# A change to a kernel

A Trainium2 kernel in Tile. Each change is traced through the code before it is run; then its result is given, and at the end why.

## The inputs

From the reference program:

~~~python
kernel_name = 'mk_decoder_preln_d1_seqx_r4_d495e4'
~~~

The reference program's inputs, by name, type and shape:

~~~text
x: float32 [2, 1024, 256]
ctx_1024: float32 [2, 154, 256]
fside_Bx16xSxS2_0: float32 [2, 16, 1024, 154]
mask_Bx16xSxS2_bk1: bool [2, 16, 1024, 154]
L0_attn_w_qkv: float32 [256, 768]
L0_attn_w_out: float32 [512, 256]
L0_attn_alpha: float32 [16]
L0_attn_beta: float32 [16]
L0_xattn_Wq: float32 [256, 1024]
L0_xattn_bq: float32 [1024]
L0_xattn_Wk: float32 [256, 1024]
L0_xattn_bk: float32 [1024]
L0_xattn_Wv: float32 [256, 1024]
L0_xattn_bv: float32 [1024]
L0_xattn_Wo: float32 [1024, 256]
L0_xattn_bo: float32 [256]
L0_ffn_gate_w: float32 [8, 256]
L0_ffn_gate_b: float32 [8]
L0_ffn_w1: float32 [8, 256, 352]
L0_ffn_b1: float32 [8, 352]
L0_ffn_w3: float32 [8, 256, 352]
L0_ffn_b3: float32 [8, 352]
L0_ffn_w2: float32 [8, 352, 256]
L0_ffn_b2: float32 [8, 256]
L0_ffn_sw1: float32 [256, 352]
L0_ffn_sb1: float32 [352]
L0_ffn_sw3: float32 [256, 352]
L0_ffn_sb3: float32 [352]
L0_ffn_sw2: float32 [352, 256]
L0_ffn_sb2: float32 [256]
~~~

## The kernel

This version passes the check below. Parts that the changes do not touch are left out, as marked.

~~~python
from contextlib import ExitStack
import concourse.bass as bass
import concourse.tile as tile
from concourse import mybir
from concourse.masks import make_identity
from concourse._compat import with_exitstack
F32 = mybir.dt.float32
U8 = mybir.dt.uint8
I32 = mybir.dt.int32
AF = mybir.ActivationFunctionType
ALU = mybir.AluOpType
AX = mybir.AxisListType
P = 128
BLK = 512
TPB = BLK // P
LN_EPS = 1e-5
DEN_EPS = 1e-6
MASKED = 2.0**64
FLOOR = 2.0**60
@with_exitstack
def tile_decoder_layer(
    ctx: ExitStack,
# ... lines 23 to 50 left out
):
    nc = tc.nc
    B, T, D = x.shape
    H, SK = fside.shape[1], fside.shape[3]
    E, _, HID = w1.shape
    DK = Wq.shape[1] // H
    ND = D // P
    NBB = T // BLK
    NBLK = B * NBB
    NO = Wq.shape[1] // P
    HG = 4
    KR = SK - P
    HP = 64
    NR = 2 * H
    HCH = [(c * P, min(P, HID - c * P)) for c in range((HID + P - 1) // P)]
    NHC = len(HCH)
    NTOK = B * T
    NB = 2 * NTOK // P + E - 1
    REG = NTOK + 1
    PSUM = bass.MemoryType.PSUM
    const = ctx.enter_context(tc.tile_pool(name="const", bufs=1))
    resid = ctx.enter_context(tc.tile_pool(name="resid", bufs=1))
    small = ctx.enter_context(tc.tile_pool(name="small", bufs=3))
    xnp = ctx.enter_context(tc.tile_pool(name="xn", bufs=2))
    rwp = ctx.enter_context(tc.tile_pool(name="rw", bufs=1))
    xctx = ExitStack()
    xconst = xctx.enter_context(tc.tile_pool(name="xconst", bufs=1))
    ps_mm = ctx.enter_context(tc.tile_pool(name="ps_mm", bufs=3, space=PSUM))
    ps_tp = ctx.enter_context(tc.tile_pool(name="ps_tp", bufs=1, space=PSUM))
    ps_sc = ctx.enter_context(tc.tile_pool(name="ps_sc", bufs=2, space=PSUM))
    turns = [-(10**6)]
    def mm_tile():
        turns[0] += 1
        if turns[0] > 0 and turns[0] % 4 == 0:
            return tp_tile()
        return ps_mm.tile([P, 512], F32, tag="mm", name="mm")
    def tp_tile():
        return ps_tp.tile([P, 512], F32, tag="tp", name="tp")
    def sc_tile():
        return ps_sc.tile([P, 2, 512], F32, tag="sc", name="sc")
    ident = const.tile([P, P], F32, tag="ident", name="ident")
    make_identity(nc, ident)
    xr = [resid.tile([P, TPB, D], F32, tag=f"xr{i}", name=f"xr{i}") for i in range(NBLK)]
    def load_x(blk, parts=1):
        b, r = divmod(blk, NBB)
        n = TPB // parts
        for i in range(parts):
            q0 = r * BLK + i * n * P
            nc.sync.dma_start(
                out=xr[blk][:, i * n : (i + 1) * n, :],
                in_=x[b, q0 : q0 + n * P, :].rearrange("(t p) d -> p t d", p=P),
            )
    ab = const.tile([2 * H, 1], F32, tag="ab", name="ab")
    nc.scalar.dma_start(out=ab, in_=alpha_beta)
    load_x(0, 2)
    Wq_sb = xconst.tile([P, ND, NO * P], F32, tag="Wq", name="Wq_sb")
    bq_sb = const.tile([P, NO], F32, tag="bq", name="bq_sb")
    bk_sb = const.tile([P, NO], F32, tag="bk", name="bk_sb")
    bv_sb = const.tile([P, NO], F32, tag="bv", name="bv_sb")
    bo_bc = const.tile([P, D], F32, tag="bo", name="bo_bc")
    iota_f = const.tile([P, NB], F32, tag="iota_f", name="iota_f")
    part_f = const.tile([P, 1], F32, tag="part_f", name="part_f")
    U_sb = const.tile([P, P], F32, tag="U", name="U_sb")
    ones_sb = const.tile([P, P], F32, tag="ones", name="ones_sb")
    gT_sb = const.tile([P, ND, E], F32, tag="gT", name="gT_sb")
    gb_bc = const.tile([P, E], F32, tag="gb", name="gb_bc")
    b1_sb = const.tile([P, NHC, E + 1], F32, tag="b1", name="b1_sb")
    b3_sb = const.tile([P, NHC, E + 1], F32, tag="b3", name="b3_sb")
    kT = xconst.tile([P, NO, B * SK], F32, tag="kT", name="kT")
    v_sb = xconst.tile([P, B, H * DK], F32, tag="v", name="v_sb")
    vr_sb = xconst.tile([P, B, H * DK], F32, tag="vr", name="vr_sb")
# ... lines 122 to 127 left out
    keep = const.tile([P, E * TPB], F32, tag="keep", name="keep")
    keep2 = const.tile([P, E * 2], F32, tag="keep2", name="keep2")
# ... lines 130 to 132 left out
    part_i = const.tile([P, 1], I32, tag="part_i", name="part_i")
    nc.gpsimd.iota(part_i, pattern=[[0, 1]], base=0, channel_multiplier=1)
    nc.vector.tensor_copy(part_f, part_i)
    iota_i = const.tile([P, NB], I32, tag="iota_i", name="iota_i")
    nc.gpsimd.iota(iota_i, pattern=[[1, NB]], base=0, channel_multiplier=0)
    nc.vector.tensor_copy(iota_f, iota_i)
    tok2 = const.tile([P, NTOK // P], F32, tag="tok2", name="tok2")
# ... lines 140 to 144 left out
    halves = const.tile([P, E], F32, tag="halves", name="halves")
    nc.vector.tensor_scalar_mul(halves, iota_f[:, :E], 0.5)
    DX = D + 2 + E
    x_tab = tc.dram_tile([E * REG, DX], F32, name="x_tab")
    y_tab = tc.dram_tile([2 * NTOK + P, D], F32, name="y_tab")
    half = const.tile([P, 1], F32, tag="half", name="half")
    nc.gpsimd.memset(half, -0.5)
    rank = const.tile([P, E], F32, tag="rank", name="rank")
    for e in range(E):
        nc.gpsimd.memset(rank[:, e : e + 1], float(E - e))
    def first_norm(lnT):
        src = xr[0]
        st = small.tile([P, TPB, 6], F32, tag="st", name="st")
        mv = small.tile([P, TPB, 2], F32, tag="mv", name="mv")
        rstd = small.tile([P, TPB], F32, tag="rstd", name="rstd")
        nmr = small.tile([P, TPB], F32, tag="nmr", name="nmr")
        xn = xnp.tile([P, TPB, DX], F32, tag="xn", name="xn")
        for h in range(2):
            some = slice(2 * h, 2 * h + 2)
            for t in (2 * h, 2 * h + 1):
                nc.vector.bn_stats(st[:, t, :], src[:, t, :])
                nc.vector.bn_aggr(mv[:, t, :], st[:, t, :])
            nc.gpsimd.tensor_scalar(rstd[:, some], mv[:, some, 1], LN_EPS, None, ALU.add)
            nc.gpsimd.tensor_tensor(
                rstd[:, some], rstd[:, some], half[:, 0:1].to_broadcast([P, 2]), ALU.pow
            )
        for t in range(TPB):
# ... lines 172 to 201 left out
    def layernorm_early(blk, lnT):
        src = xr[blk]
        st = small.tile([P, TPB, 6], F32, tag="st", name="st")
        mv = small.tile([P, TPB, 2], F32, tag="mv", name="mv")
        rstd = small.tile([P, TPB], F32, tag="rstd", name="rstd")
        nmr = small.tile([P, TPB], F32, tag="nmr", name="nmr")
# ... lines 208 to 217 left out
        xn = xnp.tile([P, TPB, DX], F32, tag="xn", name="xn")
# ... lines 219 to 232 left out
    def layernorm(blk, lnT, xn, t0=0, nt=TPB):
        src = xr[blk]
        tiles = range(t0, t0 + nt)
        st = small.tile([P, TPB, 6], F32, tag="st", name="st")
        mv = small.tile([P, TPB, 2], F32, tag="mv", name="mv")
# ... lines 238 to 242 left out
        rstd = small.tile([P, TPB], F32, tag="rstd", name="rstd")
        some = slice(t0, t0 + nt)
        nc.gpsimd.tensor_scalar(rstd[:, some], mv[:, some, 1], LN_EPS, None, ALU.add)
        nc.gpsimd.tensor_tensor(
            rstd[:, some], rstd[:, some], half[:, 0:1].to_broadcast([P, nt]), ALU.pow
        )
        yield
# ... lines 250 to 268 left out
    def ln_tiles(blk):
        return (
            resid.tile([P, ND, BLK], F32, tag=f"lnT{blk}", name=f"lnT{blk}"),
            xnp.tile([P, TPB, DX], F32, tag="xn", name="xn"),
        )
    def lnT_tile(blk):
        return resid.tile([P, ND, BLK], F32, tag=f"lnT{blk}", name=f"lnT{blk}")
    lnTq = {}
    kw = xctx.enter_context(tc.tile_pool(name="kw", bufs=1))
    bctx = ExitStack()
    def pool(name, bufs, **kw_):
        return bctx.enter_context(
            tc.tile_pool(name=name, bufs=bufs, reuse_waits="tile", **kw_)
        )
# ... lines 283 to 287 left out
    lp = linear.enter_context(tc.tile_pool(name="lp", bufs=2, side="right"))
    weights = ExitStack()
    wk = weights.enter_context(tc.tile_pool(name="wk", bufs=1, side="right"))
    wqkv_sb = kw.tile([P, ND, 3 * D], F32, tag="wqkv", name="wqkv_sb")
    ctxT_sb = wk.tile([P, ND, B * SK], F32, tag="ctxT", name="ctxT_sb")
    Wk_sb = wk.tile([P, ND, NO * P], F32, tag="Wk", name="Wk_sb")
    Wv_sb = wk.tile([P, ND, H * DK], F32, tag="Wv", name="Wv_sb")
# ... lines 295 to 304 left out
    wout_sb = kw.tile([P, 2 * ND, D], F32, tag="wout", name="wout_sb")
    nc.sync.dma_start(out=wout_sb, in_=w_out.rearrange("(c p) o -> p c o", p=P))
    for blk in range(2, NBLK):
# ... lines 308 to 317 left out
    HD = D // H
    NX = 2 * ND
    TG = P // NR
    TQ = BLK // TG
    sel = kw.tile([P, NX, NR], F32, tag="sel", name="sel")
    selT = kw.tile([P, NX * P], F32, tag="selT", name="selT")
    decay = kw.tile([P, NX], F32, tag="decay", name="decay")
    def rows_of(j):
        return slice(j * NR, (j + 1) * NR)
    def make_selT(j):
        st = selT[rows_of(j), :]
        nc.gpsimd.memset(st, 1.0)
        nc.gpsimd.affine_select(
            out=st, in_=st, compare_op=ALU.is_ge, fill=0.0, base=0,
            pattern=[[1, NX * P]], channel_multiplier=-HD,
        )
        nc.gpsimd.affine_select(
            out=st, in_=st, compare_op=ALU.is_ge, fill=0.0, base=HD - 1,
            pattern=[[-1, NX * P]], channel_multiplier=HD,
        )
    def make_sel():
        nc.gpsimd.memset(sel, 1.0)
        nc.gpsimd.affine_select(
            out=sel, in_=sel, compare_op=ALU.is_ge, fill=0.0, base=0,
            pattern=[[P, NX], [-HD, NR]], channel_multiplier=1,
        )
        nc.gpsimd.affine_select(
            out=sel, in_=sel, compare_op=ALU.is_ge, fill=0.0, base=HD - 1,
            pattern=[[-P, NX], [HD, NR]], channel_multiplier=-1,
        )
# ... lines 348 to 360 left out
    ctx2 = wk.tile([P, ND, B, KR], F32, tag="ctx2", name="ctx2")
    v2 = wk.tile([B * KR, H * DK], F32, tag="v2", name="v2")
    nbk = wk.tile([P, NO], F32, tag="nbk", name="nbk")
    def prepare_kv():
        nc.gpsimd.tensor_scalar(nbk, bk_sb, -1.0 / (MASKED * float(DK) ** 0.5), None, ALU.mult)
        yield
        for b in range(B):
            nc.gpsimd.tensor_copy(ctx2[:, :, b, :], ctxT_sb[:, :, b * SK + P : (b + 1) * SK])
        nc.gpsimd.memset(vr_sb, 0.0)
    def keys(o):
        ps = mm_tile()
        for c in range(ND):
            nc.tensor.matmul(
                ps[:, : B * SK], lhsT=Wk_sb[:, c, o * P : (o + 1) * P],
                rhs=ctxT_sb[:, c, :], start=(c == 0), stop=(c == ND - 1),
            )
        return lambda: nc.scalar.activation(
            kT[:, o, :], ps[:, : B * SK], AF.Identity, bias=nbk[:, o : o + 1],
            scale=-1.0 / (MASKED * float(DK) ** 0.5),
        )
    def vals(b, n0):
        ps = mm_tile()
        for c in range(ND):
            nc.tensor.matmul(
                ps, lhsT=ctxT_sb[:, c, b * SK : b * SK + P],
                rhs=Wv_sb[:, c, n0 : n0 + 512],
                start=(c == 0), stop=(c == ND - 1),
            )
        nc.scalar.copy(v_sb[:, b, n0 : n0 + 512], ps)
# ... lines 390 to 407 left out
    def bias_rows():
        b_rows = wk.tile([E + 1, 2 * HID], F32, tag="brow", name="b_rows")
        for i, bt in enumerate((b1_sb, b3_sb)):
            tp = mm_tile()
            for c, (h0, hn) in enumerate(HCH):
                nc.tensor.transpose(
                    tp[: E + 1, h0 : h0 + hn], bt[:hn, c, :], ident[:hn, :hn]
                )
            nc.scalar.copy(b_rows[:, i * HID : (i + 1) * HID], tp[: E + 1, :HID])
        nc.sync.dma_start(out=b_tab, in_=b_rows)
    later = []
    mapped = []
    state = [
        lp.tile([P, 2, NX], F32, tag=f"state{b}", name=f"state{b}", bufs=1) for b in range(B)
    ]
    class Linear:
        def __init__(self, blk):
            self.blk = blk
            self.b, self.r = divmod(blk, NBB)
            self.k, self.q, self.rks = {}, {}, {}
        def begin(self):
            self.num = lp.tile([P, NX, BLK], F32, tag="num", name="num", bufs=1)
            self.rden = lp.tile([P, TQ], F32, tag="rden", name="rden", bufs=1)
        def project(self, o, ps=None):
            ps = mm_tile() if ps is None else ps
            for c in range(ND):
                nc.tensor.matmul(
                    ps, lhsT=wqkv_sb[:, c, o * P : (o + 1) * P], rhs=lnTa[self.blk][:, c, :],
                    start=(c == 0), stop=(c == ND - 1),
                )
            return ps
        def make(self, what, c):
            dst = lp.tile([P, BLK], F32, tag=what, name=what)
            getattr(self, what)[c] = dst
            ps = self.project(c + (ND if what == "k" else 0))
            e = lp.tile([P, BLK], F32, tag="e", name="e")
            nc.scalar.activation(e, ps, AF.Exp)
            nc.scalar.activation(dst, ps, AF.Relu)
            mapped.append(
                lambda: nc.vector.scalar_tensor_tensor(dst, e, 1.0, dst, ALU.min, ALU.add)
            )
        def make_v(self, c, ps=None):
            ps = self.project(2 * ND + c, ps)
            k = self.k[c]
            later.append(lambda: nc.vector.tensor_tensor(k, ps, k, ALU.mult))
        def scan(self, kv, c, f, out, data):
            xi = f * ND + c
            at = state[self.b][:, kv, xi : xi + 1]
            nc.vector.tensor_tensor_scan(
                out, decay[:, xi : xi + 1].to_broadcast([P, BLK]), data,
                at if self.r else 0.0, ALU.mult, ALU.add,
            )
            if self.r < NBB - 1:
                nc.vector.tensor_copy(at, out[:, BLK - 1 :])
        def scan_k(self, c, f):
            self.rks[c, f] = lp.tile([P, BLK], F32, tag="rks", name="rks", bufs=4)
            self.scan(0, c, f, self.rks[c, f], self.k[c])
        def times_q(self, c, f):
            nc.vector.tensor_tensor(self.rks[c, f], self.rks[c, f], self.q[c], ALU.mult)
        def scan_kv(self, c, f):
            self.scan(1, c, f, self.num[:, f * ND + c, :], self.k[c])
        def num_q(self, c, f):
            n = self.num[:, f * ND + c, :]
            nc.vector.tensor_tensor(n, n, self.q[c], ALU.mult)
# ... lines 472 to 482 left out
            def take():
                nc.vector.tensor_scalar_max(self.rden, den[:, :TQ], DEN_EPS)
                nc.vector.reciprocal(self.rden, self.rden)
# ... lines 486 to 502 left out
        def result(self, t0, ps=None):
            ps = mm_tile() if ps is None else ps
            po = ps.rearrange("p (t d) -> p t d", d=D)
            for i in range(2):
                at = (t0 + i) * P
                for xi in range(NX):
                    nc.tensor.matmul(
                        po[:, i, :], lhsT=self.num[:, xi, at : at + P],
                        rhs=wout_sb[:, xi, :], start=(xi == 0), stop=(xi == NX - 1),
                    )
            dst = xr[self.blk][:, t0 : t0 + 2, :]
            later.append(lambda: nc.vector.tensor_tensor(dst, po, dst, ALU.add))
# ... lines 515 to 553 left out
    def take_later():
        for take in mapped + later:
            take()
        mapped.clear()
        later.clear()
# ... lines 559 to 561 left out
    NT = NTOK // P
    book = rwp.tile([P, 3 * NT * E], F32, tag="book", name="book")
# ... lines 564 to 566 left out
    def add_bo(blk):
        nc.gpsimd.tensor_tensor(
            xr[blk], xr[blk], bo_bc.unsqueeze(1).to_broadcast([P, TPB, D]), ALU.add
        )
    def query_norm(blk):
        lnTq[blk] = lnT_tile(blk)
        yield from layernorm_early(blk, lnTq[blk])
        add_bo(blk)
# ... lines 575 to 580 left out
    with region:
        L = [Linear(blk) for blk in range(NBLK)]
# ... lines 583 to 586 left out
        def do(*pieces):
            for p in pieces:
                next(p, None)
        def on_dve():
            for take in mapped + later:
                take()
            mapped.clear()
            later.clear()
# ... lines 595 to 658 left out
        xq = xnp.tile([P, TPB, DX], F32, tag="xn", name="xn")
# ... lines 660 to 671 left out
    HL = HID - (NHC - 1) * P
    O3, O2 = ND * HID, 2 * ND * HID
    WROW = O2 + NHC * D
# ... lines 675 to 689 left out
    def router(part, blk, lnT, xn, t0, nt):
# ... lines 691 to 699 left out
        def wide(ap):
            return ap.unsqueeze(2).to_broadcast([P, nt, E])
        def row(ap):
            return ap.unsqueeze(1).to_broadcast([P, nt, E])
        def both(ap):
            return ap.unsqueeze(1).to_broadcast([P, 2, nt, E])
        m = small.tile([P, nt], F32, tag=f"rm{nt}", name="rm")
        sc = small.tile([P, nt, E], F32, tag=f"rsc{nt}", name="rsc", bufs=2)
        bi = small.tile([P, nt, E], F32, tag=f"rbi{nt}", name="rbi", bufs=2)
        eq = small.tile([P, nt, E], F32, tag=f"req{nt}", name="req", bufs=2)
        m2 = small.tile([P, 2, nt], F32, tag=f"rm2{nt}", name="rm2")
        eq2 = small.tile([P, 2, nt, E], F32, tag=f"req2{nt}", name="req2", bufs=2)
# ... lines 712 to 720 left out
        ts = slice(blk * TPB + t0, blk * TPB + t0 + nt)
        some = slice(t0, t0 + nt)
        for i in range(2):
            yield
# ... lines 725 to 733 left out
        ch = small.tile([P, E, nt], F32, tag=f"rc{nt}", name="rc", bufs=2)
        cc = small.tile([P, E, nt], F32, tag=f"rcc{nt}", name="rcc", bufs=2)
# ... lines 736 to 741 left out
        nc.vector.tensor_tensor(eq, ch_t, row(halves), ALU.mult)
        nc.vector.tensor_reduce(xn[:, some, D + 1], eq, AX.X, ALU.add)
        nc.gpsimd.tensor_copy(xn[:, some, D], tok2[:, ts])
        nc.gpsimd.tensor_copy(xn[:, some, D + 2 :], sc)
        yield
        pp = mm_tile()
# ... lines 748 to 767 left out
        def scatter(t, i):
            at = blk * TPB + t
            nc.gpsimd.memset(gap_t, 0.0)
            put = nc.gpsimd.indirect_dma_start(
                out=x_tab, in_=xn[:, t, :], in_offset=None,
                out_offset=bass.IndirectOffsetOnAxis(ap=slot[:, i, at : at + 1], axis=0),
            ).ins
            for other in puts:
                tc.declare_no_dep(put, other, reason="rows of x_tab are written once")
            puts.append(put)
# ... lines 778 to 783 left out
    def put_rows(how_many=99):
        for go in scatters[:how_many]:
            go()
        del scatters[:how_many]
    gap_t = rwp.tile([P, 1], F32, tag="gap", name="gap_t")
    NT = NTOK // P
    slot = rwp.tile([P, 2, NT], I32, tag="slot", name="slot")
    carry = [rwp.tile([P, E], F32, tag=f"carry{i}", name=f"carry{i}") for i in range(NBLK + 2)]
    nc.vector.tensor_scalar(carry[0], iota_f[:, :E], float(REG), 1.0, ALU.mult, ALU.add)
    def shared_weights(pool):
        Ws = pool.tile([P, WROW], F32, tag="Ws", name="Ws_sb", bufs=1)
        load_expert(Ws, sw1, sw3, sw2, b2[E : E + 1, :])
        return Ws
    def store(blk, t):
        b, r = divmod(blk, NBB)
        q0 = r * BLK + t * P
        nc.sync.dma_start(out=out[b, q0 : q0 + P, :], in_=xr[blk][:, t, :])
    def shared_expert(blk, pool, Ws_sb, more=None, then=None):
        lnT = lnT3[blk][0]
        h_sb = pool.tile([P, NHC, BLK], F32, tag="h", name="h_sb")
        nc.gpsimd.memset(h_sb[HL : HL + 1, NHC - 1, :], 1.0)
        gated = []
        def gate_all():
            for to, of in gated:
                nc.scalar.activation(to, of, AF.Silu)
            gated.clear()
        for c, (h0, hn) in enumerate(HCH):
# ... lines 811 to 821 left out
            a = pool.tile([P, BLK], F32, tag="a", name="a", bufs=2)
# ... lines 823 to 852 left out
    def block_table(pool):
        def tab_tile(shape, name, dtype=F32):
            return pool.tile(shape, dtype, tag=name, name=name)
# ... lines 856 to 881 left out
        def of_block(val, name):
            d = tab_tile([P, E - 1], name + "d")
            nc.vector.tensor_tensor(d, val[:, 1:], val[:, : E - 1], ALU.subtract)
            pr = tab_tile([P, NB, E - 1], "ofb")
            nc.vector.tensor_tensor(
                pr, past, d.unsqueeze(1).to_broadcast([P, NB, E - 1]), ALU.mult
            )
            r = tab_tile([P, NB], name)
            nc.vector.tensor_reduce(r, pr, AX.X, ALU.add)
            nc.vector.tensor_tensor(r, r, val[:, 0:1].to_broadcast([P, NB]), ALU.add)
            return r
# ... lines 893 to 917 left out
    NG = H // HG
    with bctx:
        ss = [pbz.tile([P, HG, SK], F32, tag=f"s{i}", name=f"s{i}") for i in range(5)]
        srs = [pbz.tile([P, 2, HP], F32, tag=f"sr{i}", name=f"sr{i}") for i in range(6)]
        for t_ in srs:
            nc.gpsimd.memset(t_, 0.0)
        class Group:
            def __init__(self, blk, g):
                self.blk, self.b, self.g = blk, blk // NBB, g
                self.qT, self.fs, self.mk = [], [], []
            def load(self, t):
                q0 = (self.blk % NBB) * BLK + t * P
                for tiles, name, src in ((self.fs, "fs", fside), (self.mk, "mk", mask)):
                    dst = pbf.tile([P, HG, SK], src.dtype, tag=name, name=name)
                    nc.sync.dma_start(
                        out=dst,
                        in_=src[
                            self.b, HG * self.g : HG * (self.g + 1), q0 : q0 + P, :
                        ].rearrange("h p k -> p h k"),
                    )
                    tiles.append(dst)
            def q_proj(self, pair):
# ... lines 940 to 946 left out
                def take():
                    qT = pbq.tile([P, BLK], F32, tag="qT", name="qT")
                    nc.scalar.activation(qT, ps, AF.Identity, bias=bq_sb[:, o : o + 1])
                    self.qT.append(qT)
                return take
            def turn(self, t, s, sr):
                if t == 0:
                    self.pT = pbp.tile([P, HG + 1, BLK], F32, tag="pT", name="pT")
# ... lines 955 to 970 left out
            def values(self):
# ... lines 972 to 990 left out
                def take(pair):
                    oT = pbo[0].tile([P, BLK], F32, tag="oT", name="oT")
                    o = 2 * self.g + pair
                    nc.scalar.activation(oT, pss[pair], AF.Identity, bias=bv_sb[:, o : o + 1])
                    oTs[self.blk].append(oT)
                return take
        def score(gr, t):
            sc = sc_tile()
            for pair in range(2):
                for par in range(2):
                    rows = slice(par * DK, (par + 1) * DK)
                    nc.tensor.matmul(
                        sc[:, par, pair * SK : (pair + 1) * SK],
                        lhsT=gr.qT[pair][rows, t * P : (t + 1) * P],
                        rhs=kT[rows, 2 * gr.g + pair, gr.b * SK : (gr.b + 1) * SK],
                        start=True, stop=True,
                    )
            return sc
        def weigh(gr, t, sc, s):
            begun = nc.vector.tensor_tensor(
                s[:, :, :SK].rearrange("p (pair par) k -> p par pair k", par=2),
                sc[:, :, : 2 * SK].rearrange("p par (pair k) -> p par pair k", pair=2),
                gr.fs[t].rearrange("p (pair par) k -> p par pair k", par=2),
                ALU.mult,
            ).ins
            turn_is.append(begun.name)
        def hide(gr, t, s):
            nm = small.tile([P, HG], F32, tag="nm", name="nm")
            for j in range(HG):
                nc.vector.tensor_tensor_reduce(
                    s[:, j, :], s[:, j, :], gr.mk[t][:, j, :], MASKED, FLOOR,
                    ALU.add, ALU.min, nm[:, j : j + 1],
                )
            return nm
        def power(s, nm):
            sums = small.tile([P, HG], F32, tag="sums", name="sums")
            for j in range(HG):
                nc.scalar.activation(
                    s[:, j, :SK], s[:, j, :SK], AF.Exp, bias=nm[:, j : j + 1], scale=-1.0,
                    accum_out=sums[:, j : j + 1],
                )
            return sums
        def divide(s, sr, sums):
            nc.vector.reciprocal(sums, sums)
            nc.gpsimd.tensor_tensor(
                s[:, :, :P], s[:, :, :P], sums.unsqueeze(2).to_broadcast([P, HG, P]), ALU.mult
            )
            nc.gpsimd.tensor_tensor(
                sr[:, :, : 2 * KR].rearrange("p a (h k) -> p a h k", h=2),
                s[:, :, P:SK].rearrange("p (a h) k -> p a h k", a=2),
                sums.rearrange("p (a h) -> p a h", a=2).unsqueeze(3).to_broadcast([P, 2, 2, KR]),
                ALU.mult,
            )
        def project_out(blk, t):
            ps = mm_tile()
            for o in range(NO):
                nc.tensor.matmul(
                    ps[:, :D], lhsT=oTs[blk][o][:, t * P : (t + 1) * P], rhs=Wo_sb[0][:, o, :],
                    start=(o == 0), stop=(o == NO - 1),
                )
            def take():
                dst = xr[blk][:, t, :]
                nc.vector.tensor_tensor(dst, ps[:, :D], dst, ALU.add)
            return take
        parts = [(blk, 0, TPB) for blk in range(NBLK - 1)]
        parts += [(NBLK - 1, 0, 2), (NBLK - 1, 2, 2)]
        def finish(part):
            blk, t0, nt = parts[part]
            if t0 == 0:
                lnT3[blk] = ln_tiles(blk)
            yield from layernorm(blk, *lnT3[blk], t0, nt)
            yield from router(part, blk, *lnT3[blk], t0, nt)
# ... lines 1063 to 1065 left out
        N = len(steps)
        LEAD = 4
# ... lines 1068 to 1073 left out
        def linear_rest():
            for blk in range(1, NBLK):
                yield from second if blk == 1 else L[blk].pieces()
                if blk == NBLK - 1:
                    yield
                    take_later()
                    linear.close()
                yield from query_norm(blk)
        pbo, Wo_sb = [], []
        def rest_of_kv():
# ... lines 1084 to 1094 left out
            pbw = bctx.enter_context(tc.tile_pool(name="pbw", bufs=1))
            Wo_sb.append(pbw.tile([P, NO, D], F32, tag="Wo", name="Wo_sb"))
            nc.sync.dma_start(out=Wo_sb[0], in_=Wo.rearrange("(c p) o -> p c o", p=P))
        def other_norms():
            for blk in range(2, NBLK):
                yield from ln[blk]
        ZR = 4
        def clear_table():
# ... lines 1103 to 1109 left out
            for dst, src in with_zeros:
                fill = nc.sync.dma_start(out=dst, in_=src).ins
                tc.add_manual_dep(
# ... lines 1113 to 1120 left out
        def ahead():
            side[:] = [p for p in side if next(p, side) is not side]
        def on(pieces, how_many=99):
            for _ in range(how_many):
                next(pieces, None)
# ... lines 1126 to 1132 left out
        with region:
# ... lines 1134 to 1136 left out
            for n in range(N + 6):
# ... lines 1138 to 1173 left out
                if n == N - TPB:
                    hb = ctx.enter_context(tc.tile_pool(name="hb", bufs=2, side="right"))
# ... lines 1176 to 1192 left out
            for take in behind:
                take()
            while side:
                ahead()
            def project_out_of(blk, u):
                project_out(blk, u)()
                yield
            turns[0] = 0
            late = [finish(NBLK - 1), finish(NBLK)]
            wo = (None for of in open_ for _ in project_out_of(*of))
            put_rows(6)
            on(wo, 1)
            on(late[0], 1)
            tabs = ctx.enter_context(tc.tile_pool(name="tabs", bufs=1, side="right"))
            table = block_table(tabs)
            next(table)
            for which, pieces in (
                (late[0], 1), (wo, 1), (late[0], 2), (wo, 1),
                (late[0], 1), (late[1], 1), (late[0], 1), (late[1], 1), (late[0], 3),
                (dense[1], 1), (late[1], 2), (dense[1], 1), (late[1], 1), (late[0], 1),
                (late[1], 2), (late[0], 2), (late[1], 2), (dense[1], 1), (dense[0], 1),
                (late[1], 1), (late[0], 1), (late[1], 1), (table, 1), (late[1], 2),
                (dense[0], 1), (dense[1], 2), (dense[2], 2),
            ):
                on(which, pieces)
                put_rows()
    xctx.close()
    wpool = ctx.enter_context(tc.tile_pool(name="wf", bufs=1))
    W_sb = wpool.tile([P, E, WROW], F32, tag="W", name="W_sb")
    for e in range(E):
        load_expert(W_sb[:, e, :], w1[e], w3[e], w2[e], b2[e : e + 1, :])
    b13 = wpool.tile([P, E, 2 * HID], F32, tag="b13", name="b13")
    nc.sync.dma_start(
        out=b13.rearrange("p e h -> p (e h)"),
        in_=b_tab[:E, :].rearrange("e h -> (e h)").partition_broadcast(P),
    )
    tab = ctx.enter_context(tc.tile_pool(name="tab", bufs=1))
    mpool = ctx.enter_context(tc.tile_pool(name="moe", bufs=3))
    def tab_tile(shape, name, dtype=F32):
        return tab.tile(shape, dtype, tag=name, name=name)
    rows, eidx, eidx_i, beyond, away, ends_i = of_blocks
    HW_ = NHC * P
    hs = [tab_tile([P, HW_], f"hs{i}") for i in range(4)]
    for t_ in hs:
        nc.gpsimd.memset(t_[:, HID:], 0.0)
        nc.gpsimd.memset(t_[:, HID : HID + 1], 1.0)
    class Slots:
        def __init__(self, i):
            self.i = i
        def fetch(self):
            i = self.i
            self.xb = mpool.tile([P, DX], F32, tag="xb", name="xb", bufs=6)
            get = nc.gpsimd.indirect_dma_start(
                out=self.xb, out_offset=None, in_=x_tab,
                in_offset=bass.IndirectOffsetOnAxis(ap=rows[:, i : i + 1], axis=0),
            ).ins
            for put in puts:
                tc.add_manual_dep(
                    get, put.name,
                    mybir.DependencyInfo(
                        mybir.DependencyClass.Sync, mybir.DependencyReason.DATA
                    ),
                    reason="any row of x_tab",
                )
        def turn_in(self):
            i = self.i
            self.ev = nc.values_load(
                eidx_i[0:1, i : i + 1],
                engines=[mybir.EngineType.PE, mybir.EngineType.DVE],
                min_val=0, max_val=E - 1,
                skip_runtime_bounds_check_because="a count of E - 1 comparisons",
            )
            tp = mm_tile()
            for c in range(ND):
                nc.tensor.transpose(
                    tp[:, c * P : (c + 1) * P], self.xb[:, c * P : (c + 1) * P], ident
                )
            self.xT = mpool.tile([P, ND, P], F32, tag="xT", name="xT")
            nc.scalar.copy(self.xT.rearrange("p c q -> p (c q)"), tp[:, : ND * P])
        def up(self):
            ev = self.ev
            ab = sc_tile()
            for d in range(ND):
                for j, o in enumerate((0, O3)):
                    at = o + d * HID
                    nc.tensor.matmul(
                        ab[:, j, :HID], lhsT=self.xT[:, d, :],
                        rhs=W_sb[:, bass.ds(ev, 1), at : at + HID].rearrange("p a h -> p (a h)"),
                        start=(d == 0), stop=(d == ND - 1),
                    )
            self.a = a = mpool.tile([P, 2, HID], F32, tag="ea", name="ea", bufs=2)
            nc.vector.tensor_tensor(
                a, ab[:, :, :HID],
                b13[:, bass.ds(ev, 1), :].rearrange("p a (j h) -> p (a j) h", j=2), ALU.add,
            )
            nc.vector.tensor_tensor(a[:, 0, :], a[:, 0, :], a[:, 1, :], ALU.mult)
        def gate_up(self):
            self.h = hs[self.i % len(hs)]
            nc.scalar.activation(self.h[:, :HID], self.a[:, 0, :], AF.Silu)
        def turn_hidden(self):
            i = self.i
            tp = mm_tile()
            for c in range(NHC):
                nc.tensor.transpose(
                    tp[:, c * P : (c + 1) * P], self.h[:, c * P : (c + 1) * P], ident
                )
            self.hT = mpool.tile([P, NHC, P], F32, tag="hT", name="hT", bufs=2)
            nc.vector.tensor_copy(self.hT.rearrange("p c q -> p (c q)"), tp[:, :HW_])
            to_f = mpool.tile([P, 1], F32, tag="to_f", name="to_f")
            nc.vector.scalar_tensor_tensor(
                to_f, self.xb[:, D + 1 : D + 2], eidx[:, i : i + 1], self.xb[:, D : D + 1],
                ALU.is_lt, ALU.add,
            )
            nc.vector.tensor_tensor(to_f, to_f, beyond[:, i : i + 1], ALU.add)
            self.to = mpool.tile([P, 1], I32, tag="to", name="to")
            nc.vector.tensor_tensor(self.to, to_f, away, ALU.min)
            self.by = mpool.tile([P, 1], F32, tag="by", name="by")
            nc.vector.tensor_copy(self.by, self.xb[:, D + 2 :][:, bass.ds(self.ev, 1)])
        def down(self):
            po = mm_tile()
            for c, (h0, hn) in enumerate(HCH):
                kn = hn + 1 if c == NHC - 1 else hn
                nc.tensor.matmul(
                    po[:, :D], lhsT=self.hT[:kn, c, :],
                    rhs=W_sb[
                        :kn, bass.ds(self.ev, 1), O2 + c * D : O2 + (c + 1) * D
                    ].rearrange("p a d -> p (a d)"),
                    start=(c == 0), stop=(c == NHC - 1),
                )
            y = mpool.tile([P, D], F32, tag="y", name="y", bufs=2)
            nc.scalar.activation(y, po[:, :D], AF.Copy, scale=self.by[:, 0:1])
            nc.gpsimd.indirect_dma_start(
                out=y_tab, in_=y, in_offset=None,
                out_offset=bass.IndirectOffsetOnAxis(ap=self.to[:, 0:1], axis=0),
            )
    yts = {}
    def fetch_rows():
        for blk in (3, 2, 0, 1):
            for a in range(TPB // 2):
                at = blk * TPB + 2 * a
                row = W_sb[:, at // 2, : 4 * D].rearrange("p (b i d) -> p b i d", b=2, i=2)
                yts[blk, a] = row
                nc.sync.dma_start(
                    out=row,
                    in_=y_tab[2 * P * at : 2 * P * (at + 2), :].rearrange(
                        "(b p i) d -> p b i d", b=2, i=2
                    ),
                )
    def add_rows(blk, t):
        return [(ident, yts[blk, t // 2][:, t % 2, i, :]) for i in range(2)]
    def combine():
        for blk in (2, 0, 1):
            for a in range(TPB // 2):
                dst = xr[blk][:, 2 * a : 2 * a + 2, :]
                for i in range(2):
                    nc.vector.tensor_tensor(dst, yts[blk, a][:, :, i, :], dst, ALU.add)
                b, r = divmod(blk, NBB)
                q0 = r * BLK + 2 * a * P
                nc.sync.dma_start(
                    out=out[b, q0 : q0 + 2 * P, :].rearrange("(t p) d -> p t d", p=P), in_=dst
                )
                yield
    back = combine()
    ENGINES = {
        mybir.EngineType.PE, mybir.EngineType.DVE,
        mybir.EngineType.Activation, mybir.EngineType.Pool,
    }
    def routed(blocks, fill=None):
        n = len(blocks)
        for k in blocks[:3]:
            k.fetch()
        for k in blocks[:2]:
            k.turn_in()
        for i in range(n + 2):
            if i + 3 < n:
                blocks[i + 3].fetch()
            if i >= 2:
                blocks[i - 2].turn_hidden()
            if i < n:
                blocks[i].up()
            if i + 2 < n:
                blocks[i + 2].turn_in()
            if i < n:
                blocks[i].gate_up()
            elif fill:
                next(fill[i - n])
            if i >= 2:
                blocks[i - 2].down()
    NF = NB - (E - 1) // 2
    used = nc.values_load(
        ends_i[0:1, 0:1], engines=list(ENGINES), min_val=0, max_val=NB,
        skip_runtime_bounds_check_because="a sum of counts of blocks",
    )
    with tc.manual_schedule(engines=ENGINES):
        routed([Slots(i) for i in range(NF)], dense[2:])
    with tc.If(used > NF):
        with tc.manual_schedule(engines=ENGINES):
            routed([Slots(i) for i in range(NF, NB)])
    with tc.manual_schedule(engines=ENGINES):
        fetch_rows()
        for blk, some in zip((3, 2, 2, 3, 3, 3), (0, 0, 0, 2, 2, 2)):
            next(dense[blk])
            on(back, some)
def _arrays(i):
    import numpy as np
    a = {n: np.asarray(v) for n, v in i.items()}
    D = a["x"].shape[2]
    def cols(v):
        return v.reshape(-1, 128).T
    def shared(name):
        v = a["L0_ffn_" + name]
        return np.concatenate([v, a["L0_ffn_s" + name][None]])
    return [
        ("x", a["x"]),
        ("ctxT", a["ctx_1024"].reshape(-1, D).T),
        ("fside", a["fside_Bx16xSxS2_0"]),
        ("mask", a["mask_Bx16xSxS2_bk1"]),
        ("w_qkv", a["L0_attn_w_qkv"]),
        ("w_out", a["L0_attn_w_out"]),
        ("alpha_beta", np.concatenate([a["L0_attn_alpha"], a["L0_attn_beta"]])[:, None]),
        ("Wq", a["L0_xattn_Wq"]),
        ("bq", cols(a["L0_xattn_bq"])),
        ("Wk", a["L0_xattn_Wk"]),
        ("bk", cols(a["L0_xattn_bk"])),
        ("Wv", a["L0_xattn_Wv"]),
        ("bv", a["L0_xattn_bv"]),
        ("Wo", a["L0_xattn_Wo"]),
        ("bo", a["L0_xattn_bo"]),
        ("gate_wT", a["L0_ffn_gate_w"].T),
        ("gate_b", a["L0_ffn_gate_b"]),
        ("w1", a["L0_ffn_w1"]),
        ("b1", shared("b1").T),
        ("w3", a["L0_ffn_w3"]),
        ("b3", shared("b3").T),
        ("w2", a["L0_ffn_w2"]),
        ("b2", shared("b2")),
        ("sw1", a["L0_ffn_sw1"]),
        ("sw3", a["L0_ffn_sw3"]),
        ("sw2", a["L0_ffn_sw2"]),
    ]
def kernel(**inputs):
    import numpy as np
    import concourse.bacc as bacc
    from concourse.bass_utils import run_bass_kernel_spmd
    nc = bacc.Bacc("TRN2", target_bir_lowering=False, num_devices=1)
    arrays, args = {}, []
    for name, v in _arrays(inputs):
        v = np.ascontiguousarray(v)
        arrays[f"in_{name}"] = v
        args.append(
            nc.dram_tensor(f"in_{name}", v.shape, mybir.dt.from_np(v.dtype), kind="ExternalInput").ap()
        )
    shape = tuple(np.shape(inputs["x"]))
    args.append(nc.dram_tensor("out", shape, F32, kind="ExternalOutput").ap())
    with tile.TileContext(nc) as tc:
        tile_decoder_layer(tc, *args)
    r = run_bass_kernel_spmd(nc, [arrays], core_ids=[0])
    return r.results[0]["out"]
~~~

## The check

Each version is built for the chip and then run in the instruction-level simulator with its race detector on. The run must end, and the outputs must be finite and agree with the reference within bounds. A version can fail by a data race, a semaphore race, a deadlock, NaN or inf, wrong values, a read of memory that it has not written, or a refusal by the build. The simulator fills memory that was never written with NaN and refuses most reads of bytes that still belong to an earlier tile. Tile gives a tile its slot at its first write; tiles of one tag take their slots in the order in which the code first writes them, while other ready work may be reordered; a deadlock over slots is found when the kernel is built. The race detector takes semaphore waits and drains, with what follows from them, as order. Queue order serves between TensorE's matmuls and transposes, except in the row-tile case below; on another engine it does not order a compute instruction's write after an earlier compute instruction's read, whatever the distance. It also counts as data races, when nothing orders them, two engines on one PSUM bank and 32-partition quadrant, reads included; two matmuls from different row tiles of one tiling mode into one bank and quadrant; and two Pool instructions in which different Q7 cores both read or both write the same 16 partitions, the cores being counted from each operand's start partition. A wait on an engine's compute instruction covers its earlier compute instructions. Most reads of SBUF or PSUM bytes last written under another tensor's name are refused, padding included.

## Change 1, to the kernel above

~~~diff
--- before.py
+++ after.py
@@ -1390,7 +1390,7 @@
             routed([Slots(i) for i in range(NF, NB)])
     with tc.manual_schedule(engines=ENGINES):
         fetch_rows()
-        for blk, some in zip((3, 2, 2, 3, 3, 3), (0, 0, 0, 2, 2, 2)):
+        for blk, some in zip((2, 2, 3, 3, 3), (0, 1, 1, 2, 2)):
             next(dense[blk])
             on(back, some)
 def _arrays(i):
~~~

### Trace

1. The only hunk is the tail loop. The pieces were (3, 2, 2, 3, 3, 3) with combine counts (0, 0, 0, 2, 2, 2). They are now (2, 2, 3, 3, 3) with (0, 1, 1, 2, 2). It touches the generators `dense[2]`, `dense[3]` and `back`, hence `xr[2]`, `xr[3]`, `xr[0]`, `xr[1]`, the row views `yts` inside `W_sb`, the PSUM tiles the pieces take, and the stores to `out`. No pool, tag, shape or index expression changes.

2. Combine count. Before, 0+0+0+2+2+2 = 6. After, 0+1+1+2+2 = 6. `combine` yields once per (blk, a) for blk in (2, 0, 1) and a in 0..1, which is 6 pieces. Each stores two tiles of `out`, so blocks 2, 0 and 1 are still all stored. This count closes.

3. Order of `combine` against `dense[2]`. Trip 1: `next(dense[2])`, no combine. Trip 2: `next(dense[2])`, then block 2, a=0. Trip 3: `next(dense[3])`, then block 2, a=1. Trip 4: `dense[3]`, then block 0, both halves. Trip 5: `dense[3]`, then block 1, both halves. Could a store of block 2 leave before its shared part is added? Both tail pieces of `dense[2]` are traced before the first combine, as in the old order, and Tile tracks accesses to `xr[2]` in that order. Any add of `dense[2]` precedes the combine add and the store. Closed by `next(dense[blk])` standing before `on(back, some)`.

4. Row data. `fetch_rows()` still runs first. It writes `yts[blk, a] = row` as views of `W_sb[:, at // 2, : 4 * D]`. Combine reads these views on DVE under the same tile name, so the DMA-to-DVE dependency is tracked. Moving combine forward only makes DVE wait earlier for block 2's rows. Is there a cycle? The fetches depend on the y scatters and on the last reads of `W_sb`, all earlier in the program. None depends on a tail piece, so no cycle appears.

5. Count of the dense pieces. `dense[2]`: 2 in the list at `(dense[2], 2)`, 1 in `routed(..., dense[2:])` at i = n through `next(fill[i - n])`, and 2 in the tail: 5, unchanged. `dense[1]` in the printed list: 1+1+1+2 = 5. `dense[3]`: none in the printed list, 1 as `fill[1]` at i = n+1, and 4 in the old tail: 5. The new tail has 3, so `dense[3]` gets 4.

6. Does the fifth piece carry work? The body of `shared_expert` between its `a` tile and its end is left out, as is the creation of `dense`, so the piece boundaries cannot be read. The printed lines do constrain them. The calls are bare `next`, so the old fifth call reached a yield rather than the generator's end. The printed counts for blocks 1, 2 and 3 are all 5, which is 1 + TPB with TPB = 4: one piece for the hidden part and one per token tile would fit exactly. `add_rows(blk, t)` and `store(blk, t)` are also per tile.

7. Who else finishes block 3? `combine` loops over `(2, 0, 1)` and never touches block 3. `fetch_rows` fetches block 3 first, and its rows can be consumed only through `add_rows`, which returns identity operands for extra matmuls. So the shared expert of block 3 must do the down projection, the routed-row add and, through `then`, the `store` of each tile. Nothing after the loop advances `dense[3]`: the function ends with it.

8. Trips for `dense[3]` under that reading. The fill call makes the hidden part. Tail trips 3, 4 and 5 make tiles 0, 1 and 2. Tile 3 is never requested. Its `store(3, 3)` would write `out[b, q0 : q0 + 128, :]` with b, r = divmod(3, NBB) and q0 = r*512 + 384. That DMA is not emitted, so 128 rows of `out` have no writer. If pieces are grouped otherwise, the last call still most likely holds a final down and store.

9. Form of the failure. No on-chip instruction reads the missing rows, so there is no refused read. No wait is left without its increment, because Tile derives waits only from emitted instructions. A dropped generator raises nothing at build. The `out` tensor is declared `ExternalOutput` and written only by stores. Memory never written is filled with NaN, so the missing rows come back as NaN.

10. Weighing. The combine reordering closes. The shortened `dense[3]` does not: one piece is lost, and block 3 has no other path to `out`. The forecast is a non-finite output in the last tile of block 3. The remaining doubt is whether the unseen last piece is empty, and whether the output starts as NaN or as a finite fill, which would make it wrong values.

Verdict before the run: it produces NaN or inf (chance of passing: 7 in 100).

### Result

The version produced NaN or inf.

~~~text
output 0 (2, 1024, 256): relative error nan (under 2e-2 is asked for); farthest at (1, 768, 0): nan for 19.978166580200195; 65536 of 524288 elements are not finite
~~~

## Trying a fix

Step 8 found the fault: the fourth tail piece of `dense[3]` is never requested. The 65536 non-finite elements are 256 rows of 256, starting at (1, 768, 0), so tiles 2 and 3 of block 3 are missing, not tile 3 alone. The shortened `zip` must regain that call.

~~~diff
--- before.py
+++ after.py
@@ -1391,5 +1391,5 @@
     with tc.manual_schedule(engines=ENGINES):
         fetch_rows()
-        for blk, some in zip((2, 2, 3, 3, 3), (0, 1, 1, 2, 2)):
+        for blk, some in zip((2, 2, 3, 3, 3, 3), (0, 1, 1, 2, 2, 0)):
             next(dense[blk])
             on(back, some)
~~~

`dense[3]` is again advanced four times in the tail, as in the passing version, so its last piece should emit the stores of tiles 2 and 3. The combine counts still add up to 6 and keep their early places. The new risk is that the last piece now follows all combines in the manual schedule, where a held PSUM or pool slot could block. Both `dense[2]` pieces still precede the combines of block 2, and `combine` itself allocates no PSUM or pool tile, so the risk is small. Chance of passing: 93 in 100.

The patched version passed the check.

The run confirms that a fourth tail call of `dense[3]` restores every missing row; the patched version was not run on a chip. It cures the fault and keeps the new piece order and the early combines. "Must regain that call" is too strong: `next(dense[3])` after the loop would serve too. That the last piece emits both tiles' stores is likely, resting on left-out lines.

## Why change 1 failed

A Python generator traces only the pieces that are requested, and Tile schedules only traced instructions. `combine` walks `for blk in (2, 0, 1)`, so block 3 reaches `out` through its own dense pieces alone. Before the change, four tail calls after the one through `next(fill[i - n])` protected its stores. A chip would be harmed too: no instruction would store those rows, so they would hold whatever was there before (not run).

The trace in hindsight. The trace's forecast was right. Steps 5 and 7 decided it: `dense[3]` drops from five calls to four, and no other path stores block 3.

Step 6's "one per token tile would fit exactly" was a guess over left-out lines, and the 256 missing rows do not fit it.

Step 8 is false in "so 128 rows of `out` have no writer": tiles 2 and 3 are both missing. Its "Tail trips 3, 4 and 5 make tiles 0, 1 and 2" is false as well in so far as it counts tile 2 as finished, since those trips ran and tile 2 did not reach `out`. Step 10 repeats the error in "in the last tile of block 3".

The failing run settles both open doubts: the last piece is not empty, and the unwritten output reads as NaN. The patched version, which keeps the combines at the earlier trips and both `dense[2]` pieces in front, supports steps 3 and 4.

To carry over. When a schedule list that drives Python generators by bare `next` is edited, recount the calls per generator over every list and fill that advances it, and check that the last piece, which may hold the stores, is still reached.
